# A change to a kernel

A Trainium2 kernel in Tile for eight cores. Each change is traced through the code before it is run; then its result is given, and at the end why.

## The inputs

From the reference program:

~~~python
kernel_name = 'mk_decoder_preln_d1_seqx_r2_d578eb'
~~~

The reference program's inputs, by name, type and shape, before any split over the cores:

~~~text
x: bfloat16 [8, 512, 512]
ctx_1024: bfloat16 [8, 512, 512]
L0_attn_W_attn: bfloat16 [512, 1536]
L0_attn_b_attn: bfloat16 [1536]
L0_attn_W_proj: bfloat16 [512, 512]
L0_attn_b_proj: bfloat16 [512]
L0_attn_q_gamma: bfloat16 [32]
L0_attn_q_beta: bfloat16 [32]
L0_attn_k_gamma: bfloat16 [32]
L0_attn_k_beta: bfloat16 [32]
L0_xattn_Wq: bfloat16 [512, 512]
L0_xattn_bq: bfloat16 [512]
L0_xattn_Wk: bfloat16 [512, 512]
L0_xattn_bk: bfloat16 [512]
L0_xattn_Wv: bfloat16 [512, 512]
L0_xattn_bv: bfloat16 [512]
L0_xattn_Wo: bfloat16 [512, 512]
L0_xattn_bo: bfloat16 [512]
L0_ffn_w_gate: bfloat16 [2048, 512]
L0_ffn_w_up: bfloat16 [2048, 512]
L0_ffn_w_down: bfloat16 [512, 2048]
~~~

## The kernel

This version passes the check below. Lines that stand in the diff are not repeated here, as marked.

~~~python
import contextlib
import concourse.bass as bass
import concourse.tile as tile
from concourse import mybir
DT = mybir.dt
F32, BF16, FP16 = DT.float32, DT.bfloat16, DT.float16
ALU = mybir.AluOpType
AF = mybir.ActivationFunctionType
AX = mybir.AxisListType
MESH = ("core_a", "core_b", "hbm")
P, T, D, H, HD, INNER = 128, 512, 512, 16, 32, 2048
NT = T // P
NC = D // P
UH = 4
NU = NT * H // UH
UT = H // UH
NCH = 8
EPS = 1e-5
NEG = -1e30
CAUSAL = -1e9
SCALE = HD ** -0.5
GROUPS = [list(range(8))]
def input_shard_spec():
    return {
        "x": (MESH, None, None),
        "ctx_1024": (MESH, None, None),
        "L0_ffn_w_gate": (MESH, None),
        "L0_ffn_w_up": (MESH, None),
        "L0_ffn_w_down": (None, MESH),
    }
def kernel(tc, ins, outs):
    nc = tc.nc
    out = outs[0]
    V, S, G, PE = nc.vector, nc.scalar, nc.gpsimd, nc.tensor
    with contextlib.ExitStack() as es:
        cp = es.enter_context(tc.sbuf_pool(name="const", bufs=1))
        wp = es.enter_context(tc.sbuf_pool(name="work", bufs=2))
        sp = es.enter_context(tc.sbuf_pool(name="small", bufs=4))
        ps_o = es.enter_context(tc.psum_pool(name="ps_o", bufs=1))
        pro_stack = contextlib.ExitStack()
        pro = pro_stack.enter_context(tc.sbuf_pool(name="pro", bufs=1))
        ps_pro = pro_stack.enter_context(tc.psum_pool(name="ps_pro", bufs=7))
        mode = ["pro"]
        banks = {}
        turn = [0]
        def pm(shape, dtype=F32):
            if mode[0] == "pro":
                return ps_pro.tile(shape, dtype, name="p")
            if mode[0] == "main":
                return banks["m"].tile(shape, dtype, name="m")
            turn[0] += 1
            nm = "ambem"[turn[0] % 5]
            return banks[nm].tile(shape, dtype, name=nm)
# ... lines 54 to 63 stand in the diff
            nc.scalar.dma_start(out=wattn[:, c], in_=war[:, c])
        nc.sync.dma_start(out=x_sb[:, 2:4], in_=xr[:, 2:4])
        rvec = {}
        for n, w in (("L0_attn_b_attn", 3 * D), ("L0_attn_q_gamma", HD), ("L0_attn_q_beta", HD), ("L0_attn_k_gamma", HD),
                     ("L0_attn_k_beta", HD), ("L0_xattn_bk", D), ("L0_xattn_bv", D), ("L0_xattn_bq", D),
                     ("L0_attn_b_proj", D), ("L0_xattn_bo", D)):
            rvec[n] = cp.tile([1, w], BF16, name="row" + n)
        small = list(rvec)
        def load_rows(names):
            for n in names:
                nc.sync.dma_start(out=rvec[n][:], in_=ins[n][:].unsqueeze(0))
        load_rows(small[0:5])
        ctxT = pro.tile([P, NC, T], BF16, name="ctxT")
        nc.sync.dma_start_transpose(out=ctxT[:], in_=ins["ctx_1024"][0])
        wT = {}
        for n in ("Wk", "Wv", "Wq", "Wo"):
            wT[n] = (pro if n in ("Wk", "Wv") else cp).tile([P, NC, D], BF16, name="wT" + n)
        for n in ("Wk", "Wv"):
            nc.sync.dma_start_transpose(out=wT[n][:], in_=ins["L0_xattn_" + n][:, :])
        load_rows(small[5:])
        wproj = cp.tile([P, NC, D], BF16, name="wproj")
        nc.sync.dma_start(out=wproj[:], in_=ins["L0_attn_W_proj"][:, :].rearrange("(c p) o -> p c o", p=P))
        nc.sync.dma_start_transpose(out=wT["Wq"][:], in_=ins["L0_xattn_Wq"][:, :])
        wl = pro.tile([P, 3, 1024], BF16, name="wl")
        nc.sync.dma_start_transpose(out=wl[:, 0].rearrange("p (c o) -> p c o", c=NC), in_=ins["L0_ffn_w_gate"][:, :])
        nc.sync.dma_start_transpose(out=wl[:, 1].rearrange("p (c o) -> p c o", c=NC), in_=ins["L0_ffn_w_up"][:, :])
        nc.sync.dma_start_transpose(out=wl[:, 2].rearrange("p (c o) -> p c o", c=2), in_=ins["L0_ffn_w_down"][:, :])
        nc.sync.dma_start_transpose(out=wT["Wo"][:], in_=ins["L0_xattn_Wo"][:, :])
        def const(shape, dtype, name, value):
            t = cp.tile(shape, dtype, name=name)
            V.memset(t[:], value)
            return t
        neghalf = const([P, 1], F32, "neghalf", -0.5)
        eps_col = const([P, 1], F32, "eps_col", EPS)
        magic = const([P, 1], F32, "magic", -1536.0)
        ident = const([P, P], BF16, "ident", 0.0)
        G.affine_select(out=ident[:], in_=ident[:], compare_op=ALU.not_equal, fill=1.0, base=0, pattern=[[-1, P]], channel_multiplier=1)
        cmask = const([P, P], BF16, "cmask", 0.0)
        G.affine_select(out=cmask[:], in_=cmask[:], compare_op=ALU.is_ge, fill=CAUSAL, base=0, pattern=[[-1, P]], channel_multiplier=1)
        hmask = const([P, 4], F32, "hmask", 1.0)
        G.affine_select(out=hmask[:], in_=hmask[:], compare_op=ALU.is_ge, fill=0.0, base=0, pattern=[[-HD, 4]], channel_multiplier=1)
        G.affine_select(out=hmask[:], in_=hmask[:], compare_op=ALU.is_ge, fill=0.0, base=HD - 1, pattern=[[HD, 4]], channel_multiplier=-1)
        ones_row = const([1, P], BF16, "ones_row", 1.0)
        ones_bf = const([P, P], BF16, "ones_bf", 1.0)
        ones_f = const([P, P], F32, "ones_f", 1.0)
        blk = const([P, P], BF16, "blk", 1.0 / HD)
        V.tensor_tensor(blk[:].rearrange("p (a b) -> p a b", a=4), blk[:].rearrange("p (a b) -> p a b", a=4),
                        hmask[:].unsqueeze(2).to_broadcast([P, 4, HD]), ALU.mult)
        cen = cp.tile([P, P], BF16, name="cen")
        V.tensor_tensor(cen[:], ident[:], blk[:], ALU.subtract)
        ident16 = cp.tile([P, P], FP16, name="ident16")
        V.tensor_copy(ident16[:], ident[:])
# ... lines 116 to 131 stand in the diff
                for c in range(4):
                    PE.transpose(pt[:, c], src[:, (a + c) * P:(a + c + 1) * P], ident[:])
                S.copy(dst[:, a:a + 4], pt[:])
        def transpose_q(dst, src, n):
            for a in range(0, n, 4):
                pt = pm([P, 4, P], FP16)
                for c in range(4):
# ... lines 139 to 181 stand in the diff
            if b < 4:
# ... lines 183 to 227 stand in the diff
            PE.matmul(pt[:, 0:3], ones_f[:], tot[:, 0:3], start=True, stop=True)
# ... lines 229 to 238 stand in the diff
                cc.wait_inc(cc.sems[0], 16, acquire=[wall[:]])
        x1s, xqs, x2s, osb, selfo = {}, {}, {}, {}, {}
        outr = out.rearrange("r (t p) d -> t p r d", p=P)
        obank = ps_o.tile([P, 3, UH, HD + 1], F32, name="obank")
        def normalize(o, o_ps):
            rec = sp.tile([P, UH, 1], F32, name="rec")
            V.reciprocal(rec[:], o_ps[:, :, HD:HD + 1])
            V.tensor_tensor(o, o_ps[:, :, 0:HD], rec[:].to_broadcast([P, UH, HD]), ALU.mult)
        ov = {}
        def out_transpose(key, o):
            ov[key] = wp.tile([P, NC, P], BF16, name="oT")
            transpose_tile(ov[key][:], o[:].rearrange("p h d -> p (h d)"), NC)
        def out_project(key, w, brow):
            pp = pm([P, D])
            for c in range(NC):
# ... lines 254 to 271 stand in the diff
            if h == 0:
                selfo[i] = wp.tile([P, H, HD], BF16, name="o"), sp.tile([P, H], F32, name="mx")
            s = pm([P, T])
            PE.matmul(s[:, 0:nk * P], qT[:, h // 4, i * P:nk * P], kpad[:, h, 0:nk * P], start=True, stop=False)
            PE.matmul(s[:, i * P:nk * P], ident[:], cmask[:], start=False, stop=True)
            sv[i, h] = s
        def self_max(i, h):
            nk = i + 1
            s, mx = sv[i, h], selfo[i][1]
            V.tensor_reduce(mx[:, h:h + 1], s[:, 0:nk * P], AX.X, ALU.max)
            dg = wp.tile([P, P], BF16, name="dg", bufs=4)
            G.tensor_scalar(dg[:], ident[:], mx[:, h:h + 1], -1.0, ALU.mult, ALU.mult)
            sv[i, h] = dg
        def self_exp(i, h):
            nk = i + 1
            dg = sv[i, h]
            st = pd()
            for j in range(nk):
                PE.matmul(st[:, j], kpad[:, h, j * P:(j + 1) * P], qT[:, h // 4, i * P:nk * P], start=True, stop=False)
                PE.matmul(st[:, j], ones_bf[:], dg[:], start=False, stop=j != i)
                if j == i:
                    PE.matmul(st[:, j], cmask[:], ident[:], start=False, stop=True)
            pT = wp.tile([P, 4, P], BF16, name="pTs", bufs=3)
            S.activation(pT[:, 0:nk], st[:, 0:nk], AF.Exp)
            sv[i, h] = pT
# ... lines 297 to 306 stand in the diff
            x1s[i] = x1
# ... lines 308 to 314 stand in the diff
            transpose_tile(h2T[:], sv[i][:], NC)
            sv[i] = h2T
        def self_q(i):
            xq = wp.tile([P, 4, P], BF16, name="xq", bufs=3)
            pq = pm([P, 4, P])
            for b in range(4):
                for c in range(NC):
                    PE.matmul(pq[:, b], wT["Wq"][:, c, b * P:(b + 1) * P], sv[i][:, c], start=c == 0, stop=c == NC - 1)
            for b in range(4):
                S.activation(xq[:, b], pq[:, b], AF.Identity, bias=colf[:, 16 + b:17 + b], scale=SCALE)
            xqs[i] = xq
        def self_steps(i):
            return [lambda: out_transpose(("s", i), selfo[i][0]), lambda: out_project(("s", i), wproj, rvec["L0_attn_b_proj"]),
                    lambda: self_ln(i), lambda: self_ln2(i), lambda: self_ln3(i), lambda: self_q(i)]
        N = NT * H
# ... lines 330 to 336 stand in the diff
            ch, rounds = [], []
            if n < N:
                cd = cv["cd", n] = fp.tile([P, NCH * 8], F32, name="cands", bufs=3)
                s = cv.pop(("a", n))
                for c in range(NCH):
                    ch.append(lambda c=c: V.max(cd[:, c * 8:(c + 1) * 8], s[:, c * (T // NCH):(c + 1) * (T // NCH)]))
            u, k = (n - 1) // UH, (n - 1) % UH
            if n > 0:
                if k == 0:
                    tops[u] = fp.tile([P, UH, 3, 8], F32, name="tops", bufs=2)
                pd = cv.pop(("cd", n - 1))
                for r in range(3):
                    rounds.append(lambda r=r: V.max(tops[u][:, k, r], pd[:]))
                    if r < 2:
                        rounds.append(lambda r=r: V.match_replace(pd[:], tops[u][:, k, r], pd[:], NEG))
            for j in range(NCH):
                if j < len(rounds):
                    rounds[j]()
                if j < len(ch):
                    ch[j]()
            if n > 0 and k == UH - 1:
# ... lines 358 to 364 stand in the diff
            cv["pen", n] = pen
        def below_mask(n):
            PE.matmul(cv["b", n][:], ident[:], cv.pop(("pen", n))[:], start=False, stop=True, skip_group_check=True)
        def below_max(n):
            u, k = n // UH, n % UH
            if k == 0:
                y8s[u] = fp.tile([P, UH, 8], F32, name="y8", bufs=2)
            V.max(y8s[u][:, k], cv.pop(("b", n))[:])
            if k == UH - 1:
                oh = wp.tile([P, UH, 8], F32, name="oh")
                V.tensor_tensor(oh[:], cnts[:, u * UH:(u + 1) * UH].unsqueeze(2).to_broadcast([P, UH, 8]), tgt[:], ALU.is_equal)
                V.tensor_tensor(oh[:], oh[:], y8s[u][:], ALU.mult)
                thr[u] = sp.tile([P, UH], F32, name="thr")
# ... lines 378 to 384 stand in the diff
            cv["pen2", n] = pen
        def attend_exp(n):
            h = n % H
            pen = cv.pop(("pen2", n))
            st = pd()
            for j in range(4):
                PE.matmul(st[:, j], xkpad[:, h, j * P:(j + 1) * P], xqs[n // H][:, h // 4], start=True, stop=False)
                PE.matmul(st[:, j], pen[:, j * P:(j + 1) * P], ident[:], start=False, stop=True)
            pT = fp.tile([P, 4, P], BF16, name="pT", bufs=3)
            S.activation(pT[:], st[:], AF.Exp)
            cv["pT", n] = pT
        def attend_pv(n):
            pT = cv.pop(("pT", n))
            for j in range(4):
                PE.matmul(obank[:, 1 + n // UH % 2, n % UH], pT[:, j], xvaug[:, j, n % H], start=j == 0, stop=j == 3)
        def attend_norm(n):
            i, h = n // H, n % H
            if h == 0:
                osb[i] = wp.tile([P, H, HD], BF16, name="ox")
            if n % UH == UH - 1:
                normalize(osb[i][:, h - UH + 1:h + 1], obank[:, 1 + n // UH % 2])
        fst = {}
        def ffn_ln(i):
            x2 = fp.tile([P, D], F32, name="x2", bufs=2)
            V.tensor_tensor(x2[:], ov["x", i][:], x1s[i][:], ALU.add)
# ... lines 410 to 416 stand in the diff
            am = sp.tile([P, 4], F32, name="am")
            V.tensor_reduce(am[:, 0:1], h3[:], AX.X, ALU.max, apply_absolute_value=True)
# ... lines 419 to 427 stand in the diff
            qbT = fp.tile([P, NC, P], BF16, name="qbT")
            transpose_q(qbT[:], fst[i][2][:], NC)
            fst[i][2] = qbT
            fst[i].append(fp.tile([P, INNER], F32, name="gu"))
            fst[i].append(sp.tile([P, 4], F32, name="gmax"))
        def ffn_gate(i, k):
            am, qbT = fst[i][1:3]
# ... lines 435 to 442 stand in the diff
            G.tensor_scalar(th[:], th[:], 1.0, 1.0, ALU.mult, ALU.add)
            G.tensor_tensor(sg[:], th[:], gs[:], ALU.mult)
            fst[i, k] = sg
        def ffn_up(i, k):
            qbT = fst[i][2]
            pu = pm([P, 512])
            for c in range(NC):
                PE.matmul(pu[:], qbT[:, c], wall[:, 2 * k:2 * k + 2, 1, c * 256:(c + 1) * 256], start=c == 0, stop=c == NC - 1)
            fst[i, k] = fst[i, k], pu
        def ffn_glu(i, k):
            sg, pu = fst[i, k]
            am, gu = fst[i][1], fst[i][3]
            V.scalar_tensor_tensor(gu[:, k * 512:(k + 1) * 512], pu[:], am[:, 3:4], sg[:], ALU.mult, ALU.mult)
        def ffn_max(i, k):
            V.tensor_reduce(fst[i][4][:, k:k + 1], fst[i][3][:, k * 512:(k + 1) * 512], AX.X, ALU.max, apply_absolute_value=True)
        def ffn_quant2(i):
            gu, gmax = fst[i][3], fst[i][4]
            am2 = sp.tile([P, 3], F32, name="am2")
            V.tensor_reduce(am2[:, 0:1], gmax[:], AX.X, ALU.max)
            V.tensor_scalar(am2[:, 0:1], am2[:, 0:1], 1e-5, 1.0 / 127, ALU.max, ALU.mult)
# ... lines 463 to 469 stand in the diff
        def ffn_transpose2(i, a):
            transpose_q(fst[i][3][:, a:a + 8], fst[i][2][:, a * P:(a + 8) * P], 8)
        def ffn_down(i, a):
            if a == 0:
                fst[i][4] = pm([P, D])
            pd, gqT = fst[i][4], fst[i][3]
            for c in range(a, a + 4):
                PE.matmul(pd[:], gqT[:, c], wall[:, c // 2, 2, (c % 2) * 512:(c % 2) * 512 + 512], start=c == 0, stop=c == 15)
        def ffn_res(i):
            x3 = wp.tile([P, D], BF16, name="x3")
            V.scalar_tensor_tensor(x3[:], fst[i][4][:], fst[i][1][:, 2:3], fst[i][0][:], ALU.mult, ALU.add)
            fst[i] = x3
        def ffn_gather(i):
            gath = fp.tile([P, 8, D], BF16, name="gath")
            with tc.collective(replica_groups=GROUPS, shared_outs=[gath[:]], sems=1) as cc:
                cc.remote_dma_broadcast_einops(gath[:], fst[i][:], remote_sem=cc.sems[0], repeat="R p f -> S p R f")
                cc.wait_inc(cc.sems[0], 16, acquire=[gath[:]])
            nc.sync.dma_start(out=outr[i], in_=gath[:])
        def ffn_steps(i):
            r = [(0, 50, lambda: out_transpose(("x", i), osb[i])), (1, 50, lambda: out_project(("x", i), wT["Wo"], rvec["L0_xattn_bo"])),
                 (2, 19, lambda: ffn_ln(i)), (3, 19, lambda: ffn_ln2(i)), (4, 19, lambda: ffn_quant(i)), (5, 50, lambda: ffn_transpose(i))]
            for k in range(4):
                r.append((6 + 2 * k, 20, lambda k=k: ffn_gate(i, k)))
                r.append((7 + 2 * k, 20, lambda k=k: ffn_up(i, k)))
                r.append((8 + 2 * k, 19, lambda k=k: ffn_glu(i, k)))
                r.append((8 + 2 * k, 26, lambda k=k: ffn_max(i, k)))
            r += [(15, 35, lambda: ffn_quant2(i)), (16, 50, lambda: ffn_transpose2(i, 0)), (17, 50, lambda: ffn_transpose2(i, 8))]
# ... lines 497 to 512 stand in the diff
        for nm, n in (("a", 1), ("b", 2), ("e", 1), ("d", 1), ("m", 2)):
            banks[nm] = es.enter_context(tc.psum_pool(name="ps_" + nm, bufs=n, reuse_waits="tile"))
        LB, LA = 5, 10
        ev = [[] for _ in range(N + 60)]
        def at(slot, order, f):
            ev[slot].append((order, len(ev[slot]), f))
        scores("a", 0)
        for n in range(N + 1):
            at(n, 16, lambda n=n: cand(n))
        for n in range(N):
            if n + 1 < N:
                at(n, 31, lambda n=n: scores("a", n + 1))
            sb = n + LB if n < N - UH else N + 1 + (n - N + UH) // 2
            at(sb, 5.5, lambda n=n: scores("b", n))
            at(sb, 5.5, lambda n=n: below_sign(n))
            at(sb + 1, 4, lambda n=n: below_mask(n))
            at(sb + 1, 18, lambda n=n: below_max(n))
            sa = n + LA
            if n >= N - 2 * UH:
                sa = N + 3 + (n - N + 2 * UH) // 2
            at(sa, 5, lambda n=n: scores("e", n))
            at(sa, 5, lambda n=n: attend_mask(n))
            at(sa + 1, 6, lambda n=n: attend_exp(n))
            at(sa + 2, 7, lambda n=n: attend_pv(n))
            at(sa + 2, 48, lambda n=n: attend_norm(n))
# ... lines 538 to 544 stand in the diff
            at(t + 1, 34, lambda i=i, h=h: self_exp(i, h))
            at(t + 2, 7.5, lambda i=i, h=h: self_pv(i, h))
            at(t + 2, 7.5 if i == 1 else 48, lambda i=i, h=h: self_norm(i, h))
            if h == H - 1:
                for j, f in enumerate(self_steps(i)):
                    at(t + 2 + j, 19 if j in (2, 3) else 50, f)
# ... lines 551 to 561 stand in the diff
~~~

## The check

Each version is built for the chip and then run in the instruction-level simulator with its race detector on. The run must end, and the outputs must be finite and agree with the reference within bounds. A version can fail by a data race, a semaphore race, a deadlock, NaN or inf, wrong values, a read of memory that it has not written, or a refusal by the build. The simulator fills memory that was never written with NaN and refuses most reads of bytes that still belong to an earlier tile. Tile gives a tile its slot at its first write; tiles of one tag take their slots in the order in which the code first writes them, while other ready work may be reordered; a deadlock over slots is found when the kernel is built.

## Change 1, to the kernel above

~~~diff
--- before.py
+++ after.py
@@ -54,10 +54,14 @@
         def pd():
             if mode[0] == "pro":
                 return ps_pro.tile([P, 4, P], F32, name="p")
-            return banks["d"].tile([P, 4, P], F32, name="d")
+            if mode[0] == "tail":
+                turn[0] += 1
+            nm = "d" if mode[0] == "main" else "db"[turn[0] % 2]
+            return banks[nm].tile([P, 4, P], F32, name=nm)
         x_sb = cp.tile([P, NT, D], BF16, name="x_sb")
         xr = ins["x"][0].rearrange("(t p) d -> p t d", p=P)
-        nc.sync.dma_start(out=x_sb[:, 0:2], in_=xr[:, 0:2])
+        nc.sync.dma_start(out=x_sb[:, 0], in_=xr[:, 0])
+        nc.sync.dma_start(out=x_sb[:, 1], in_=xr[:, 1])
         wattn = pro.tile([P, NC, 3 * D], BF16, name="wattn")
         war = ins["L0_attn_W_attn"][:, :].rearrange("(c p) o -> p c o", p=P)
         for c in range(NC):
@@ -116,16 +120,6 @@
         tgt = cp.tile([P, UH, 8], F32, name="tgt")
         for j in range(8):
             V.memset(tgt[:, :, j:j + 1], float(2 * (31 - j) - T - 1))
-        def ln_stats(src):
-            st = sp.tile([P, 6], F32, name="st")
-            V.bn_stats(st[:], src)
-            mv = sp.tile([P, 2], F32, name="mv")
-            V.bn_aggr(mv[:], st[:])
-            rs = sp.tile([P, 2], F32, name="rs")
-            V.tensor_scalar(rs[:, 0:1], mv[:, 1:2], EPS, None, ALU.add)
-            G.tensor_tensor(rs[:, 0:1], rs[:, 0:1], neghalf[:], ALU.pow)
-            V.tensor_scalar(rs[:, 1:2], mv[:, 0:1], rs[:, 0:1], -1.0, ALU.mult, ALU.mult)
-            return rs
         def transpose_tile(dst, src, n):
             for a in range(0, n, 4):
                 pt = pm([P, 4, P], BF16)
@@ -139,43 +133,68 @@
                     PE.transpose(pt[:, c], src[:, (a + c) * P:(a + c + 1) * P], ident16[:])
                 S.activation(dst[:, a:a + 4], pt[:], AF.Identity, bias=magic[:])
         hT = pro.tile([P, NC, T], BF16, name="hT")
-        for t in range(NT):
-            rs = ln_stats(x_sb[:, t])
+        ln1 = {}
+        def ln_mean_var(src):
+            st = sp.tile([P, 6], F32, name="st")
+            V.bn_stats(st[:], src)
+            mv = sp.tile([P, 2], F32, name="mv")
+            V.bn_aggr(mv[:], st[:])
+            rs = sp.tile([P, 2], F32, name="rs")
+            V.tensor_scalar(rs[:, 0:1], mv[:, 1:2], EPS, None, ALU.add)
+            G.tensor_tensor(rs[:, 0:1], rs[:, 0:1], neghalf[:], ALU.pow)
+            return mv, rs
+        def ln_apply(eng, dst, src, mv, rs):
+            V.tensor_scalar(rs[:, 1:2], mv[:, 0:1], rs[:, 0:1], -1.0, ALU.mult, ALU.mult)
+            eng.tensor_scalar(dst, src, rs[:, 0:1], rs[:, 1:2], ALU.mult, ALU.add)
+        def ln1_stats(t):
+            ln1[t] = ln_mean_var(x_sb[:, t])
+        def ln1_out(t):
             h = wp.tile([P, D], BF16, name="h")
-            V.tensor_scalar(h[:], x_sb[:, t], rs[:, 0:1], rs[:, 1:2], ALU.mult, ALU.add)
+            ln_apply(V, h[:], x_sb[:, t], *ln1[t])
             transpose_tile(hT[:, :, t * P:(t + 1) * P], h[:], NC)
-        pc0 = pm([P, 20])
-        def column(j, row):
-            PE.matmul(pc0[:, j:j + 1], row, ones_row[0:1, 0:1], start=True, stop=True)
-        for j in range(8):
-            column(j, rvec["L0_attn_b_attn"][:, j * P:(j + 1) * P])
-        for j, n in enumerate(("q_gamma", "q_beta", "k_gamma", "k_beta")):
-            rep = cp.tile([1, 4, HD], BF16, name="rep" + n)
-            V.tensor_copy(rep[:], rvec["L0_attn_" + n][:].unsqueeze(1).to_broadcast([1, 4, HD]))
-            column(8 + j, rep[:].rearrange("p a b -> p (a b)"))
-        for j in range(4):
-            column(12 + j, rvec["L0_xattn_bk"][:, j * P:(j + 1) * P])
-            column(16 + j, rvec["L0_xattn_bq"][:, j * P:(j + 1) * P])
         colf = cp.tile([P, 20], F32, name="colf")
-        V.tensor_copy(colf[:], pc0[:])
-        V.tensor_scalar(colf[:, 8:10], colf[:, 8:10], SCALE, None, ALU.mult)
-        V.tensor_scalar(colf[:, 16:20], colf[:, 16:20], SCALE, None, ALU.mult)
+        def columns(lo, hi):
+            pc0 = pm([P, 20])
+            for j in range(lo, hi):
+                if j < 8:
+                    row = rvec["L0_attn_b_attn"][:, j * P:(j + 1) * P]
+                elif j < 12:
+                    n = ("q_gamma", "q_beta", "k_gamma", "k_beta")[j - 8]
+                    rep = cp.tile([1, 4, HD], BF16, name="rep" + n)
+                    V.tensor_copy(rep[:], rvec["L0_attn_" + n][:].unsqueeze(1).to_broadcast([1, 4, HD]))
+                    row = rep[:].rearrange("p a b -> p (a b)")
+                else:
+                    row = rvec["L0_xattn_bk" if j < 16 else "L0_xattn_bq"][:, (j % 4) * P:(j % 4 + 1) * P]
+                PE.matmul(pc0[:, j:j + 1], row, ones_row[0:1, 0:1], start=True, stop=True)
+            V.tensor_copy(colf[:, lo:hi], pc0[:, lo:hi])
+            for a, b in ((8, 10), (16, 20)):
+                if lo <= a < hi:
+                    V.tensor_scalar(colf[:, a:b], colf[:, a:b], SCALE, None, ALU.mult)
         qT = cp.tile([P, 4, T], BF16, name="qT")
         kpad = cp.tile([P, H, T], BF16, name="kpad")
-        for b in (0, 4, 1, 5, 2, 6, 3, 7):
+        qk = {}
+        def qk_mm(b):
             pq = pm([P, T])
             for c in range(NC):
                 PE.matmul(pq[:], wattn[:, c, b * P:(b + 1) * P], hT[:, c], start=c == 0, stop=c == NC - 1)
             raw = pro.tile([P, T], BF16, name="qraw", bufs=2)
             V.tensor_scalar(raw[:], pq[:], colf[:, b:b + 1], None, ALU.add)
+            qk[b] = raw
+        def qk_cen(b):
             pc = pm([P, T])
-            PE.matmul(pc[:], cen[:], raw[:], start=True, stop=True)
+            PE.matmul(pc[:], cen[:], qk[b][:], start=True, stop=True)
             sq = pro.tile([P, T], BF16, name="sq", bufs=2)
             S.activation(sq[:], pc[:], AF.Square)
+            qk[b] = pc, sq
+        def qk_var(b):
+            pc, sq = qk[b]
             pv = pm([P, T])
             PE.matmul(pv[:], blk[:], sq[:], start=True, stop=True)
             rstd = pro.tile([P, T], F32, name="rstd", bufs=2)
             S.activation(rstd[:], pv[:], AF.Abs_reciprocal_sqrt, bias=eps_col[:])
+            qk[b] = pc, rstd
+        def qk_out(b):
+            pc, rstd = qk.pop(b)
             j = 8 if b < 4 else 10
             qn = pro.tile([P, T], BF16, name="qn", bufs=2)
             V.scalar_tensor_tensor(qn[:], pc[:], colf[:, j:j + 1], rstd[:], ALU.mult, ALU.mult)
@@ -183,45 +202,46 @@
                 V.tensor_scalar(qT[:, b], qn[:], colf[:, j + 1:j + 2], None, ALU.add)
             else:
                 for r in range(4):
-                    G.tensor_scalar(kpad[:, (b - 4) * 4 + r], qn[:], colf[:, j + 1:j + 2], hmask[:, r:r + 1], ALU.add, ALU.mult)
+                    (V, G, G, V)[r].tensor_scalar(kpad[:, (b - 4) * 4 + r], qn[:], colf[:, j + 1:j + 2], hmask[:, r:r + 1], ALU.add, ALU.mult)
         vaug = cp.tile([P, NT, H, HD + 1], BF16, name="vaug")
         G.memset(vaug[:, :, :, HD:HD + 1], 1.0)
-        for t in range(NT):
+        xvaug = cp.tile([P, NT, H, HD + 1], BF16, name="xvaug")
+        G.memset(xvaug[:, :, :, HD:HD + 1], 1.0)
+        xkpad = cp.tile([P, H, T], BF16, name="xkpad")
+        def values(dst, t, src, w, brow):
             pv = pm([P, D])
             for c in range(NC):
-                PE.matmul(pv[:], hT[:, c, t * P:(t + 1) * P], wattn[:, c, 2 * D:], start=c == 0, stop=False)
-            PE.matmul(pv[:], ones_row[:], rvec["L0_attn_b_attn"][:, 2 * D:], start=False, stop=True)
-            S.copy(vaug[:, t, :, 0:HD], pv[:].rearrange("p (h d) -> p h d", h=H))
-        xkpad = cp.tile([P, H, T], BF16, name="xkpad")
-        xvaug = cp.tile([P, NT, H, HD + 1], BF16, name="xvaug")
-        def context_kv():
-            for b in range(4):
-                pk = pm([P, T])
-                for c in range(NC):
-                    PE.matmul(pk[:], wT["Wk"][:, c, b * P:(b + 1) * P], ctxT[:, c], start=c == 0, stop=c == NC - 1)
-                kt = pro.tile([P, T], BF16, name="qn", bufs=2)
-                S.activation(kt[:], pk[:], AF.Identity, bias=colf[:, 12 + b:13 + b])
-                for r in range(4):
-                    V.tensor_scalar(xkpad[:, b * 4 + r], kt[:], hmask[:, r:r + 1], None, ALU.mult)
-            G.memset(xvaug[:, :, :, HD:HD + 1], 1.0)
-            for t in range(NT):
-                pv = pm([P, D])
-                for c in range(NC):
-                    PE.matmul(pv[:], ctxT[:, c, t * P:(t + 1) * P], wT["Wv"][:, c], start=c == 0, stop=False)
-                PE.matmul(pv[:], ones_row[:], rvec["L0_xattn_bv"][:], start=False, stop=True)
-                S.copy(xvaug[:, t, :, 0:HD], pv[:].rearrange("p (h d) -> p h d", h=H))
+                PE.matmul(pv[:], src[:, c, t * P:(t + 1) * P], w[:, c], start=c == 0, stop=False)
+            PE.matmul(pv[:], ones_row[:], brow, start=False, stop=True)
+            S.copy(dst[:, t, :, 0:HD], pv[:].rearrange("p (h d) -> p h d", h=H))
+        def v_self(t):
+            values(vaug, t, hT, wattn[:, :, 2 * D:], rvec["L0_attn_b_attn"][:, 2 * D:])
+        def v_ctx(t):
+            values(xvaug, t, ctxT, wT["Wv"], rvec["L0_xattn_bv"][:])
+        def k_ctx(b):
+            pk = pm([P, T])
+            for c in range(NC):
+                PE.matmul(pk[:], wT["Wk"][:, c, b * P:(b + 1) * P], ctxT[:, c], start=c == 0, stop=c == NC - 1)
+            kt = pro.tile([P, T], BF16, name="kt")
+            S.activation(kt[:], pk[:], AF.Identity, bias=colf[:, 12 + b:13 + b])
+            qk["c", b] = kt
+        def k_ctx_pad(b):
+            kt = qk.pop(("c", b))
+            for r in range(4):
+                V.tensor_scalar(xkpad[:, b * 4 + r], kt[:], hmask[:, r:r + 1], None, ALU.mult)
         wscale = cp.tile([P, 9], F32, name="wscale")
         wall = cp.tile([P, 8, 3, 1024], BF16, name="wall")
-        def ffn_weights():
-            parts = cp.tile([P, 4], F32, name="wparts")
-            V.memset(parts[:], 0.0)
-            for wi in range(3):
-                junk = pro.tile([P, 1024], BF16, name="junk")
-                S.activation(junk[:], wl[:, wi], AF.Abs, accum_out=parts[:, wi:wi + 1])
-            allp = cp.tile([P, 8, 4], F32, name="allp")
+        parts = cp.tile([P, 4], F32, name="wparts")
+        allp = cp.tile([P, 8, 4], F32, name="allp")
+        V.memset(parts[:], 0.0)
+        def w_abs(wi):
+            junk = pro.tile([P, 1024], BF16, name="junk")
+            S.activation(junk[:], wl[:, wi], AF.Abs, accum_out=parts[:, wi:wi + 1])
+        def w_share():
             with tc.collective(replica_groups=GROUPS, shared_outs=[allp[:]], sems=1) as cc:
                 cc.remote_dma_broadcast_einops(allp[:], parts[:], remote_sem=cc.sems[0], repeat="R p f -> S p R f")
                 cc.wait_inc(cc.sems[0], 16, acquire=[allp[:]])
+        def w_scale():
             tot = cp.tile([P, 4], F32, name="wtot")
             V.tensor_reduce(tot[:], allp[:].rearrange("p r f -> p f r"), AX.X, ALU.add)
             pt = pm([P, 4])
@@ -229,10 +249,11 @@
             V.tensor_scalar(wscale[:, 0:3], pt[:, 0:3], 1.0 / (D * INNER), 1e-5, ALU.mult, ALU.max)
             V.tensor_scalar(wscale[:, 3:6], wscale[:, 0:3], 0.5, None, ALU.mult)
             V.tensor_scalar(wscale[:, 6:9], wscale[:, 0:3], -0.5, None, ALU.mult)
-            for wi in range(3):
-                neg = pro.tile([P, 1024], BF16, name="junk")
-                V.tensor_scalar(neg[:], wl[:, wi], wscale[:, 6 + wi:7 + wi], None, ALU.is_lt)
-                V.scalar_tensor_tensor(wl[:, wi], wl[:, wi], wscale[:, 3 + wi:4 + wi], neg[:], ALU.is_gt, ALU.subtract)
+        def w_ternary(wi):
+            neg = pro.tile([P, 1024], BF16, name="junk")
+            V.tensor_scalar(neg[:], wl[:, wi], wscale[:, 6 + wi:7 + wi], None, ALU.is_lt)
+            V.scalar_tensor_tensor(wl[:, wi], wl[:, wi], wscale[:, 3 + wi:4 + wi], neg[:], ALU.is_gt, ALU.subtract)
+        def w_send():
             with tc.collective(replica_groups=GROUPS, shared_outs=[wall[:]], sems=1) as cc:
                 cc.remote_dma_broadcast_einops(wall[:].rearrange("p r a b -> p r (a b)"), wl[:].rearrange("p a b -> p (a b)"),
                                                remote_sem=cc.sems[0], repeat="R p f -> S p R f")
@@ -254,18 +275,6 @@
                 PE.matmul(pp[:], ov[key][:, c], w[:, c], start=c == 0, stop=False)
             PE.matmul(pp[:], ones_row[:], brow[:], start=False, stop=True)
             ov[key] = pp
-        def ln_mean_var(src):
-            st = sp.tile([P, 6], F32, name="st")
-            V.bn_stats(st[:], src)
-            mv = sp.tile([P, 2], F32, name="mv")
-            V.bn_aggr(mv[:], st[:])
-            rs = sp.tile([P, 2], F32, name="rs")
-            V.tensor_scalar(rs[:, 0:1], mv[:, 1:2], EPS, None, ALU.add)
-            G.tensor_tensor(rs[:, 0:1], rs[:, 0:1], neghalf[:], ALU.pow)
-            return mv, rs
-        def ln_apply(dst, src, mv, rs):
-            V.tensor_scalar(rs[:, 1:2], mv[:, 0:1], rs[:, 0:1], -1.0, ALU.mult, ALU.mult)
-            G.tensor_scalar(dst, src, rs[:, 0:1], rs[:, 1:2], ALU.mult, ALU.add)
         sv = {}
         def self_smm(i, h):
             nk = i + 1
@@ -297,10 +306,10 @@
         def self_pv(i, h):
             pT = sv.pop((i, h))
             for j in range(i + 1):
-                PE.matmul(obank[:, 0, h % UH], pT[:, j], vaug[:, j, h], start=j == 0, stop=j == i)
+                PE.matmul(obank[:, int(i == 1), h % UH], pT[:, j], vaug[:, j, h], start=j == 0, stop=j == i)
         def self_norm(i, h):
             if h % UH == UH - 1:
-                normalize(selfo[i][0][:, h - UH + 1:h + 1], obank[:, 0])
+                normalize(selfo[i][0][:, h - UH + 1:h + 1], obank[:, int(i == 1)])
         def self_ln(i):
             x1 = wp.tile([P, D], F32, name="x1", bufs=4)
             V.tensor_tensor(x1[:], ov["s", i][:], x_sb[:, i], ALU.add)
@@ -308,7 +317,7 @@
             sv[i] = ln_mean_var(x1[:])
         def self_ln2(i):
             h2 = wp.tile([P, D], BF16, name="h")
-            ln_apply(h2[:], x1s[i][:], *sv[i])
+            ln_apply(G, h2[:], x1s[i][:], *sv[i])
             sv[i] = h2
         def self_ln3(i):
             h2T = wp.tile([P, NC, P], BF16, name="h2T")
@@ -330,7 +339,8 @@
         negs, y8s, thr, cands, tops, cv = {}, {}, {}, {}, {}, {}
         cnts = cp.tile([P, NT * H], F32, name="cnts")
         def scores(nm, n):
-            s = banks[nm].tile([P, T], F32, name=nm)
+            bank = nm if mode[0] == "main" else "ea"[n % 2]
+            s = banks[bank].tile([P, T], F32, name=bank)
             PE.matmul(s[:], xqs[n // H][:, n % H // 4], xkpad[:, n % H], start=True, stop=True, skip_group_check=True)
             cv[nm, n] = s
         def cand(n):
@@ -358,7 +368,7 @@
                 negs[u] = fp.tile([P, UH, 3, 8], F32, name="negs", bufs=5)
                 V.tensor_scalar(negs[u][:], tops[u][:], -1.0, None, ALU.mult)
         def below_sign(n):
-            sg = fp.tile([P, T], BF16, name="sgn", bufs=3)
+            sg = fp.tile([P, T], BF16, name="sgn", bufs=2)
             S.activation(sg[:], cv["b", n][:], AF.Sign, bias=negs[n // UH][:, n % UH, 2, 7:8], accum_out=cnts[:, n:n + 1])
             pen = fp.tile([P, T], BF16, name="pen", bufs=3)
             G.tensor_scalar(pen[:], sg[:], 1.0, NEG, ALU.add, ALU.mult)
@@ -378,7 +388,7 @@
                 V.tensor_reduce(thr[u][:], oh[:], AX.X, ALU.add)
         def attend_mask(n):
             u, k = n // UH, n % UH
-            lack = fp.tile([P, T], BF16, name="lack", bufs=3)
+            lack = fp.tile([P, T], BF16, name="lack", bufs=2)
             S.activation(lack[:], cv.pop(("e", n))[:], AF.Relu, bias=thr[u][:, k:k + 1], scale=-1.0)
             pen = fp.tile([P, T], BF16, name="pen2", bufs=3)
             G.tensor_scalar(pen[:], lack[:], NEG, negs[u][:, k, 0, 0:1], ALU.mult, ALU.add)
@@ -410,7 +420,7 @@
             fst[i] = [x2, ln_mean_var(x2[:])]
         def ffn_ln2(i):
             h3 = fp.tile([P, D], F32, name="h3")
-            ln_apply(h3[:], fst[i][0][:], *fst[i][1])
+            ln_apply(V if i == NT - 1 else G, h3[:], fst[i][0][:], *fst[i][1])
             fst[i][1] = h3
         def ffn_quant(i):
             h3 = fst[i][1]
@@ -419,9 +429,12 @@
             V.tensor_scalar(am[:, 0:1], am[:, 0:1], 1e-5, 1.0 / 127, ALU.max, ALU.mult)
             V.reciprocal(am[:, 1:2], am[:, 0:1])
             V.tensor_scalar(am[:, 2:3], wscale[:, 0:1], am[:, 0:1], 0.5, ALU.mult, ALU.mult)
-            V.tensor_tensor(am[:, 3:4], wscale[:, 1:2], am[:, 0:1], ALU.mult)
+            if i == NT - 1:
+                V.tensor_scalar(am[:, 3:4], wscale[:, 1:2], am[:, 0:1], am[:, 2:3], ALU.mult, ALU.mult)
+            else:
+                V.tensor_tensor(am[:, 3:4], wscale[:, 1:2], am[:, 0:1], ALU.mult)
             q16 = fp.tile([P, D], FP16, name="q16")
-            G.tensor_scalar(q16[:], h3[:], am[:, 1:2], 1536.0, ALU.mult, ALU.add)
+            (V if i == NT - 1 else G).tensor_scalar(q16[:], h3[:], am[:, 1:2], 1536.0, ALU.mult, ALU.add)
             fst[i][1] = am
             fst[i].append(q16)
         def ffn_transpose(i):
@@ -435,8 +448,13 @@
             pg = pm([P, 512])
             for c in range(NC):
                 PE.matmul(pg[:], qbT[:, c], wall[:, 2 * k:2 * k + 2, 0, c * 256:(c + 1) * 256], start=c == 0, stop=c == NC - 1)
-            th = fp.tile([P, 512], F32, name="th")
+            th = fp.tile([P, 512], F32, name="th", bufs=2)
             S.activation(th[:], pg[:], AF.Tanh, scale=am[:, 2:3])
+            if i == NT - 1:
+                sg = fp.tile([P, 512], F32, name="sg", bufs=2)
+                V.scalar_tensor_tensor(sg[:], th[:], 1.0, pg[:], ALU.add, ALU.mult)
+                fst[i, k] = sg
+                return
             gs = fp.tile([P, 512], F32, name="gs")
             S.activation(gs[:], pg[:], AF.Copy, scale=am[:, 2:3])
             sg = fp.tile([P, 512], F32, name="sg", bufs=2)
@@ -463,7 +481,8 @@
             V.reciprocal(am2[:, 1:2], am2[:, 0:1])
             V.tensor_tensor(am2[:, 2:3], wscale[:, 2:3], am2[:, 0:1], ALU.mult)
             g16 = fp.tile([P, INNER], FP16, name="g16")
-            V.tensor_scalar(g16[:], gu[:], am2[:, 1:2], 1536.0, ALU.mult, ALU.add)
+            for k in range(4):
+                V.tensor_scalar(g16[:, k * 512:(k + 1) * 512], gu[:, k * 512:(k + 1) * 512], am2[:, 1:2], 1536.0, ALU.mult, ALU.add)
             fst[i][1] = am2
             fst[i][2] = g16
             fst[i][3] = fp.tile([P, 16, P], BF16, name="gqT")
@@ -497,16 +516,56 @@
             r += [(18 + a // 4, 20, lambda a=a: ffn_down(i, a)) for a in range(0, 16, 4)]
             r += [(22, 19, lambda: ffn_res(i)), (23, 60, lambda: ffn_gather(i))]
             return r
-        context_kv()
-        ffn_weights()
+        pev = [[] for _ in range(40)]
+        B = (0, 4, 1, 5, 2, 6, 3, 7)
+        def pat(slot, order, f):
+            pev[slot].append((order, len(pev[slot]), f))
+        for t, b in enumerate(B):
+            pat(t, 4, lambda b=b: qk_mm(b))
+            pat(t + 1, 3, lambda b=b: qk_cen(b))
+            pat(t + 1, 6, lambda b=b: qk_var(b))
+            pat(t + 2, 2, lambda b=b: qk_out(b))
+        pat(2, 8, lambda: v_self(0))
+        pat(3, 8, lambda: columns(12, 20))
+        for b in range(4):
+            pat(4 + b, 8, lambda b=b: k_ctx(b))
+            pat(5 + b, 9, lambda b=b: k_ctx_pad(b))
+        for t in range(1, 4):
+            pat(7 + t, 8, lambda t=t: v_self(t))
+        for t in range(4):
+            pat(11 + t, 8, lambda t=t: v_ctx(t))
+        for wi in range(3):
+            pat(10 + 2 * wi, 9, lambda wi=wi: w_abs(wi))
+            pat(20 + wi, 9, lambda wi=wi: w_ternary(wi))
+        pat(15, 9, w_share)
+        pat(19, 9, w_scale)
+        pat(24, 9, w_send)
         for h in range(H):
-            self_smm(0, h)
-            self_max(0, h)
-            self_exp(0, h)
-            self_pv(0, h)
-            self_norm(0, h)
-        for f in self_steps(0):
-            f()
+            for i, t in ((0, 10 + h // 2), (1, 17 + h // 2)):
+                pat(t, 4, lambda i=i, h=h: self_smm(i, h))
+                pat(t, 5, lambda i=i, h=h: self_max(i, h))
+                pat(t + 1, 3, lambda i=i, h=h: self_exp(i, h))
+                pat(t + 2, 2, lambda i=i, h=h: self_pv(i, h))
+                pat(t + 2, 2, lambda i=i, h=h: self_norm(i, h))
+        for j, f in enumerate(self_steps(0)):
+            pat(19 + j, 2.5, f)
+        ms = es.enter_context(contextlib.ExitStack())
+        ms.enter_context(tc.manual_schedule(engines={mybir.EngineType.PE, mybir.EngineType.Activation, mybir.EngineType.DVE, mybir.EngineType.Pool}))
+        warm = pm([P, P])
+        for _ in range(60):
+            PE.matmul(warm[:], ones_bf[:], ones_bf[:], start=True, stop=True)
+        ln1_stats(0)
+        ln1_stats(1)
+        ln1_out(0)
+        ln1_stats(2)
+        ln1_out(1)
+        ln1_stats(3)
+        ln1_out(2)
+        ln1_out(3)
+        columns(0, 12)
+        for slot in pev:
+            for _, _, f in sorted(slot, key=lambda e: e[:2]):
+                f()
         mode[0] = "main"
         pro_stack.close()
         fp = es.enter_context(tc.sbuf_pool(name="ffn", bufs=1, reuse_waits="tile"))
@@ -538,7 +597,9 @@
             last = sa + 3
         start = {}
         for h in range(H):
-            start[1, h], start[2, h], start[3, h] = h // 2, 8 + h, 24 + h
+            start[2, h], start[3, h] = 2 + h, 20 + h
+        for j, f in enumerate(self_steps(1)):
+            at(j, 19 if j in (2, 3) else 50, f)
         for (i, h), t in start.items():
             at(t, 8, lambda i=i, h=h: self_smm(i, h))
             at(t, 36, lambda i=i, h=h: self_max(i, h))
@@ -551,11 +612,11 @@
         for i in range(NT):
             for t, order, f in ffn_steps(i):
                 at(min(H * i + H - 1 + LA + 3, last) + t, order, f)
-        with tc.manual_schedule(engines={mybir.EngineType.PE, mybir.EngineType.Activation, mybir.EngineType.DVE, mybir.EngineType.Pool}):
-            for slot in range(last):
-                for order, _, f in sorted(ev[slot], key=lambda e: e[:2]):
-                    f()
+        for slot in range(N + 3):
+            for _, _, f in sorted(ev[slot], key=lambda e: e[:2]):
+                f()
+        ms.close()
         mode[0] = "tail"
-        for slot in range(last, len(ev)):
-            for order, _, f in sorted(ev[slot], key=lambda e: e[:2]):
+        for slot in range(N + 3, len(ev)):
+            for _, _, f in sorted(ev[slot], key=lambda e: e[:2]):
                 f()
~~~

### Trace

1. The hunks in order.
- `pd()` rotates over banks "d" and "b" in the tail; the `x_sb` load splits in two.
- `ln_stats` is removed; `ln_mean_var` and `ln_apply` move up, with an engine argument.
- The prologue becomes functions: `columns`, `qk_*`, `values`, `k_ctx`, `w_*`. Tag "kt" is new (one slot), and kpad writes split over V and G.
- `self_pv` and `self_norm` use obank section 1 for i == 1.
- `scores` takes "e" or "a" in the tail; sgn and lack go from 3 to 2 slots, th from 1 to 2.
- The last FFN tile runs on V, with another scale in `am[:, 3:4]`; g16 is written in four pieces.
- A `pev` table orders the prologue under `manual_schedule`, with 60 warm matmuls. Self block 1 moves into it, and the manual region ends at slot N+3 = 67.

2. Normalisation of x. `x_sb[:, 0]` and `x_sb[:, 1]` cover the old `0:2`. The order is stats 0, 1, out 0, stats 2, out 1, stats 3, out 2, out 3, so at most two (mv, rs) pairs live among four slots. `ln_apply` completes `rs[:, 1:2]` before using it. hT is whole before slot 0. This closes.

3. Is every colf column written before its read? `columns(0, 12)` fills 0..11 and scales 8:10. `columns(12, 20)` at slot 3 fills 12..19 and scales 16:20. `qk_mm(b)` reads column b from slot 0; `k_ctx(0)` reads 12 at slot 4; `self_q(0)` reads 16 at slot 24. Each call copies only the `lo:hi` it wrote in its own pc0. Closed.

4. Pipeline of qk, first trip b=0: mm slot 0, cen and var slot 1, out slot 2. Last trip b=7: mm slot 7, cen 8, out 9. `self_smm(0, 0)` comes at slot 10. In each slot out (order 2) precedes cen (3), mm (4) and var (6), so two slots of qraw, sq, rstd and qn suffice. V takes kpad rows r=0 and 3, G takes 1 and 2, disjoint, all in SBUF, with two F32 pointer scalars sharing a dtype.

5. Does one "kt" slot lock up? In slot 5, `k_ctx(1)` (order 8) precedes `k_ctx_pad(0)` (order 9). The second kt activation on S waits for V to finish pad 0. Pad 0 needs only the first kt and hmask, and the V work in front of it comes from earlier S and PE work. V therefore arrives and releases the slot. Closed.

6. Does tag "pTs" with three slots lock up where blocks 0 and 1 meet? Slot 18, order 3 runs exp (1,0), (1,1), (0,14), (0,15). The fourth activation waits for the pT of (1,0), read by `self_pv(1, 0)` in slot 19, order 2. Between them PE has only `self_smm(1, 2)` and `(1, 3)`, which need two "p" banks. The stalled st holds one of seven; the other three st were already read. PE reaches pv(1,0) without needing the stalled activation. dg peaks at four in slot 17, equal to its four slots, and is consumed by slot 18 order 3, before the next maxima at order 5. No cycle.

7. Do the "p" banks run out? Slot 17 has four smm tiles before their maxima at order 5; slot 20 has one pp, st tiles and two s. Neither holds seven across a dependency. `warm` is written by PE from the memset ones_bf and read by nobody, so its bank is free after 60 matmuls.

8. obank is 3*4*33*4 = 1584 bytes, one bank. The Trainium skill's PSUM page says a first matmul clears the written-bits of the whole bank on its quadrants, so interleaved groups would lose sums. `self_pv` and `attend_pv` issue each group contiguously in the manual part. Block 1 uses section 1 until slot 26 of the prologue; attend groups start at main slot 12. The two uses of section 1 do not overlap in time.

9. In the tail, pv for n=56..63 falls at slots 69..72, outside the manual order. Can groups interleave? All pT share one tag, so they are first written in n order. All four matmuls of one n become ready together, after those of n-1. Section changes wait on norm through the same bank. A swap would need pT(n) before pT(n-1), which the tag order excludes.

10. Prologue to main. v_self(0) is at slot 2, v_self(1) at slot 8, before pv at 12 and 19. k_ctx_pad ends at slot 8 and v_ctx at 14. w_abs at 10, 12, 14 precedes the share at 15; w_scale 19, ternary 20..22, send 24. wall is read only from main. G stalls at its collective waits, yet sends precede them and the waits depend on no later work. The "o" tag: o[0] is released at prologue 19, o[1] at main 0, ahead of o[2] at slot 2 and o[3] at 20.

11. xqs[1] is made at main slot 5 and needed at 15. xqs[2] comes at 24 for 31, xqs[3] at 42 for 47; the latter replaces xqs[0], last read near slot 26. Closed.

12. Tail banks. Do 'b' tiles for n=62, 63 block `pd`? They are written in slot 66 and released by `below_max` in slot 67; neither that nor `below_mask` depends on a later bank. scores 56 takes "e", 57 "a", each released by its own mask. pg, pu and the down accumulator are released by work that needs no later tile of their tag. Other ready work can run meanwhile.

13. Last-tile arithmetic. Formerly sg = (th+1)*pg*am2 with am3 = w1*am0; now sg = (th+1)*pg and am3 = w1*am0*am2. The product is the same. `scalar_tensor_tensor` has one PSUM input, the page's limit for V. g16's pieces cover 0..2047.

14. Space: th adds 2048 bytes; sgn and lack give back 1024 each, net zero in "ffn". "kt" adds 1024 bytes to pro, whose listed tiles reach about 47 KiB against over 55 KiB for the ffn pool in the same place.

15. The riskiest new access is the tail's `attend_pv` into the shared obank outside the manual order; the common pT tag closes it. Opening pools inside a manual region that ends before them is left to the builder. No fault followed from the printed lines, so a pass is forecast.

Verdict before the run: it passes the check (chance of passing: 75 in 100).

### Result

The version passed the check.

## Why change 1 passed

A near version produced NaN or inf:

~~~text
concourse.bass_interp.WorkerFailure: Worker process crashed during simulation: 1 (exit code 1), 2 (exit code 1), 3 (exit code 1), 4 (exit code 1), 5 (exit code 1), 6 (exit code 1), 7 (exit code 1), 8 (exit code 1)
Worker 1 raised bass_rust.NonfiniteError: p_903 has 16384 nan elements, 25%
(The other workers' errors are in this exception's `raised`, and on stderr.)
~~~

From that version to this one:

~~~diff
--- before.py
+++ after.py
@@ -549,5 +549,5 @@
                 pat(t + 2, 2, lambda i=i, h=h: self_norm(i, h))
         for j, f in enumerate(self_steps(0)):
-            pat(19 + j, 1, f)
+            pat(19 + j, 2.5, f)
         ms = es.enter_context(contextlib.ExitStack())
         ms.enter_context(tc.manual_schedule(engines={mybir.EngineType.PE, mybir.EngineType.Activation, mybir.EngineType.DVE, mybir.EngineType.Pool}))
~~~

The weak place is the seam between the last heads of block 0 and `self_steps(0)`. For h = 15, t = 10 + 15 // 2 = 17, so `self_norm(0, 15)` runs in slot 19 at order 2. Only that call writes heads 12 to 15 of `selfo[0][0]`, which are columns 384 to 511. `out_transpose` reads all 512 columns in the same slot. `pat(19 + j, 2.5, f)` sorts it behind order 2, so the write is traced first and the read waits for it.

The near version had `pat(19 + j, 1, f)`. There the transpose was traced before the last normalisation. Heads 0 to 11 were written, heads 12 to 15 still held the simulator's NaN. `transpose_tile` fills one `[P, 4, P]` tile of 65536 elements, and its piece c = 3 is 128 × 128 = 16384 elements, 25%. The message reports exactly "16384 nan elements, 25%"; that `p_903` is this tile follows from this count and from the one line that differs, although the message names no line.

The rule comes from the code together with Tile's tracking: accesses depend on one another in the order in which the code traces them, so a read traced before its write gets no wait for it.

On a chip. No chip run of this version is shown, and a pass in the simulator leaves that open.

The trace in hindsight. The forecast was right, but the closest risk was not tested. Step 10 says "o[0] is released at prologue 19" without comparing order 2.5 of `self_steps(0)` with order 2 of `self_norm(0, 15)` in that slot; this comparison decides the case.

Step 10 is false in "G stalls at its collective waits": `cc.wait_inc` here executes nothing and holds no engine; later accesses to the acquired buffers wait.

Step 15 names the tail's `attend_pv` as riskiest, while the near run failed at the prologue seam. Step 9 is unsupported in "which the tag order excludes": the tag fixes the order in which the pT tiles are first written, not the order of the matmuls on PE that read them, and Tile gives two TensorE accesses to one bank queue order only. The pass shows that the order which was built gave right values. Step 15 left the pools inside the manual region to the builder, and the pass settles that.

To carry over. When straight-line code becomes a table of (slot, order) entries, compute for each consumer the slot and order of the last producer of every column it reads. In a shared slot, the order number, and at equal numbers the order of insertion, decides whether the read gets a dependency.
